# A change to a kernel

A Trainium2 kernel in raw Bass. Each change is traced through the code before it is run; then its result is given, and at the end why.

## The inputs

From the reference program:

~~~python
kernel_name = 'mk_seq_postln_d1_jaxref_r4_7e9052'
~~~

The reference program's inputs, by name, type and shape:

~~~text
L0_attn_x: float32 [8, 1024, 256]
L0_attn_Wq: float32 [256, 256]
L0_attn_bq: float32 [256]
L0_attn_Wk: float32 [256, 256]
L0_attn_bk: float32 [256]
L0_attn_Wv: float32 [256, 256]
L0_attn_bv: float32 [256]
L0_attn_Wo: float32 [256, 256]
L0_attn_bo: float32 [256]
L0_attn_gamma: float32 [256]
L0_attn_beta: float32 [256]
L0_ffn_w_gate: float32 [704, 256]
L0_ffn_w_up: float32 [704, 256]
L0_ffn_w_down: float32 [256, 704]
~~~

## The kernel

This version passes the check below. Parts that the changes do not touch are left out, as marked.

~~~python
from contextlib import ExitStack
import concourse.bass as bass
from concourse import mybir
F32 = mybir.dt.float32
F32R = mybir.dt.float32r
F16 = mybir.dt.float16
BF16 = mybir.dt.bfloat16
U16 = mybir.dt.uint16
ALU = mybir.AluOpType
ACT = mybir.ActivationFunctionType
AX = mybir.AxisListType
P = 128
BLK = 16
HD = 16
WIDE = 4 * HD
# ... lines 16 to 22 left out
def after(eng, sem, count):
    if count > 0:
        eng.wait_ge(sem, count)
def build(nc, x, Wq, bq, Wk, bk, Wv, bv, Wo, bo, gamma, beta, w_gate, w_up, w_down, out):
    B, S, D = x.shape
    I = w_gate.shape[0]
    KT = D // P
    TPB = S // P
    T = B * TPB
    NP = T // 2
    PPB = TPB // 2
    LAG = 4
    VW = D + I
    VB, VC = VW // BLK, 8
    XC = D // P
    HC = VC - XC
# ... lines 39 to 45 left out
    GC = P // BLK
    s_turned = nc.dram_tensor("scales_scratch", (GC, VC, P), F32, kind="Internal").ap()
    with ExitStack() as ctx:
        def sb(name, shape, dt=F32):
            return ctx.enter_context(nc.sbuf_tensor(name, shape, dt))
        def sem(name):
            return ctx.enter_context(nc.semaphore(name))
        resid = sb("resid", [P, T, D])
# ... lines 54 to 67 left out
        mhalf, mone, eps_k, upper = (sb(n, [P, 1]) for n in ("mhalf", "mone", "eps_k", "upper"))
# ... lines 69 to 105 left out
        vqc = [words(o, VC * P // 2) for o in (8947, 9587)]
# ... lines 107 to 112 left out
        end = T * D
# ... lines 114 to 121 left out
        wam, wsn, ws14, winv = (lnbuf[:, i * NB:(i + 1) * NB] for i in range(4))
        rows_st = lnbuf[0:2, 4 * NB:4 * NB + D + P]
        def halves(y):
            return y.bitcast(BF16).rearrange("p (n two) -> p n two", two=2)[:, :, 1]
        def blocks(a):
            return a.rearrange("p (g e) -> p g e", e=BLK)
        def each(a):
            return a.unsqueeze(2).broadcast_to([P, a.shape[1], BLK])
        def lines(a):
            return a.rearrange("p (r c) -> p r c", c=RW)
        xT_hi, xT_lo = (a[:, :].rearrange("p (k n) -> p k n", k=KT) for a in (actT_hi, actT_lo))
        vT_hi, vT_lo = (a[:, :].rearrange("p (s c n) -> p s c n", s=2, c=VC) for a in (actT_hi, actT_lo))
        def f32(a):
            return a.bitcast(F32)
        x_again, xs_again, rows_again = (resid[:, a:b, :] for a, b in ((4, 6), (6, 10), (10, 12)))
        xs_again = xs_again.rearrange("p (j k) d -> p j k d", j=2)
        BY_DMA = 12
        codes = wo_sb[:, :, :].rearrange("p k d -> p (k d)").bitcast(U16).rearrange("p (c n) -> p c n", c=VC)
        s_each = resid[:, 0:4, :].rearrange("p t d -> p (t d)").rearrange("p (c n) -> p c n", c=VC)
# ... lines 141 to 148 stand in the diff
        G_BANK, U_BANK, GU_BANK, T_BANK, AT_BANK, DN_BANK = 6, 7, 0, 4, 2, (3, 1)
        wk_in, wv_in, wq_in, wffn_in, rows_in, bv_in, bq_in, xb_in, late_in = (
            sem(n) for n in ("wk_in", "wv_in", "wq_in", "wffn_in", "rows_in", "bv_in", "bq_in", "xb_in", "late_in"))
        consts_set, small_set, cols_set, mask_s = sem("consts_set"), sem("small_set"), sem("cols_set"), sem("mask")
        watt_hi, watt_lo = sem("watt_hi"), sem("watt_lo")
        rows_zero, rows_st_s, rows_hi_s, rows_lo_s, rows_s = sem("rows_zero"), sem("rows_whole"), sem("rows_hi"), sem("rows_lo"), sem("rows_done")
        w_amax, w_nudged, w_scale_s, w_scaled, w_f16, w_half, w_rounded, w_deq = (
            sem(n) for n in ("w_amax", "w_nudged", "w_scales", "w_scaled", "w_f16", "w_half", "w_rounded", "w_deq"))
        wT_ps, wT_hi, wT_lo, wd_top, wd_low_copied = (
            sem(n) for n in ("wT_ps", "wT_hi", "wT_lo", "wd_top", "wd_low_copied"))
        x_in = [sem(f"x_in{i}") for i in range(PPB)]
        xT_ps, xT_hi_s, xT_lo_s = sem("xT_ps"), sem("xT_hi_done"), sem("xT_lo_done")
        kv_ps, k_exp, k_feat, v_s, k_sq, k_ssq, k_se, k_log, k_seed = (
            sem(n) for n in ("kv_ps", "k_exp", "k_feat", "v_done", "k_sq", "k_ssq", "k_se", "k_log", "k_seed"))
        nw_a, nw_b, nw_c, k_norm, k_hat = (sem(n) for n in ("newton_a", "newton_b", "newton_c", "k_norm", "k_hat"))
        kv_acc, kvt_s, mo_ps, mo_sb = sem("kv_acc"), sem("kvt_done"), sem("mo_ps"), sem("mo_sb")
        q_ps, q_r, q_e, q_feat = sem("q_ps"), sem("q_relu"), sem("q_exp"), sem("q_feat")
        xb_s = sem("x_plus_done")
        xs_out = [sem(f"xs_out{i}") for i in range(2)]
        xs_late_out, upper_zero, upper_set = sem("xs_late_out"), sem("upper_zero"), sem("upper_set")
        rows_again_in, x_again_in, xb_again, xs_again_out = (
            sem(n) for n in ("rows_again_in", "x_again_in", "xb_again", "xs_again_out"))
        xs_in = [sem(f"xs_in{i}") for i in range(2)]
        o_ps, y1_s, st_s, agg_s, ve_s, nm_s, pow_s, root_s, z1_s, zg_s, w1_s, x1_s, mv_set = (
            sem(n) for n in ("o_ps", "y1_done", "st_done", "aggregated", "ve_done", "nmean_done", "pow_done", "roots_done",
# ... lines 174 to 182 stand in the diff
        GU_TILES = 2 * I // P
        DW = KT * I
        NCH = NW // CW
        CH = [(c * CW, (c + 1) * CW) for c in range(NCH)]
        WG = []
        for n in range(KT):
            for k0, k1 in ((0, 4), (4, 6)):
                cols = [n * I + k * P for k in range(k0, k1)]
                WG.append((cols, wd_hi[:, k0:k1, n * P:(n + 1) * P], wd_lo[:, k0:k1, n * P:(n + 1) * P]))
        for i0, i1 in ((0, 4), (4, 8), (8, GU_TILES)):
            for k in range(KT):
                cols = [DW + i * D + k * P for i in range(i0, i1)]
                WG.append((cols, wgu_hi[:, k, i0 * P:i1 * P], wgu_lo[:, k, i0 * P:i1 * P]))
        CHUNK_STEP = [2, 4, 6, 8, 10, 12, 14, 16, 18, 19, 20]
        assert len(CHUNK_STEP) == NCH
        WG_STEP = {}
        for g, (cols, _, _) in enumerate(WG):
            ready = max([CHUNK_STEP[(max(cols) + P - 1) // CW] + 4] + [step + 1 for step in WG_STEP])
            WG_STEP[ready + (ready % PPB == 2)] = g
# ... lines 202 to 204 left out
        def wg_view(g):
            cols, hi, _ = WG[g]
            v = ps[:, wg_bank(g), 0:len(cols) * P]
            return v if len(hi.shape) == 2 else v.rearrange("p (k n) -> p k n", n=P)
        def wg_chunks(g):
            return (max(WG[g][0]) + P - 1) // CW + 1
        def chunk_at(step):
            return CHUNK_STEP.index(step) if step in CHUNK_STEP else None
        def there(t):
            return 0 <= t < T
        def pair(p):
            return 0 <= p < NP
        def joint(n):
            return there(n) or there(n - LAG)
        def by_dma(n):
            return joint(n) and n >= BY_DMA and (n - BY_DMA) % 2 == 0
        def earlier_by_dma(n):
            return max(0, (min(n, T + LAG) - BY_DMA + 1) // 2)
        def turned_on_pe(n):
            return n + 1 - earlier_by_dma(n + 1)
        def columns(n):
# ... lines 226 to 235 stand in the diff
            return p - 1 if p <= MERGE else p
        def mo_bank(b):
            return Q_BANK if b < B - 1 else KV_BANK + 1
        def at_bank(u):
            return T_BANK + u % 2 if u < 8 else (AT_BANK, T_BANK + 1)[u % 2] if u < 12 else AT_BANK
        def at_read(u):
            return u - 1 if u <= 12 else u
        def aggregated(t):
            return sum(min(max(c, 0), T) for c in (t + 9, t + 7, t - 4))
        def rooted(t):
            return t + 8
        FIRST, LAST = -9, T + 5
        SHIFT = 6
        MERGE = NP - 8
        TAIL = 12
        DEFER = NP - 4
        X_AGAIN = {17 + 6 * i: DEFER + i for i in range(NP - DEFER)}
        def x_biases_free(eng, p):
            eng.wait_ge(x_in[p % PPB], 16 * (p // PPB + 1))
# ... lines 255 to 260 left out
        def _(sp):
# ... lines 262 to 277 left out
            whole, part = I // P, I % P
            sp.dma_start(wraw[:, 0:DW].rearrange("p (n c) -> p n c", n=KT),
                         w_down.rearrange("(n p) c -> p n c", p=P)).then_inc(wffn_in, 16)
            sp.dma_start(gu[:, 0:whole, :], w_gate[0:whole * P, :].rearrange("(i p) d -> p i d", p=P)).then_inc(wffn_in, 16)
            sp.dma_start(gu[0:part, whole, :], w_gate[whole * P:I, :]).then_inc(wffn_in, 16)
            sp.dma_start(gu[part:P, whole, :], w_up[0:P - part, :]).then_inc(wffn_in, 16)
            sp.dma_start(gu[:, whole + 1:GU_TILES, :],
                         w_up[P - part:I, :].rearrange("(i p) d -> p i d", p=P)).then_inc(wffn_in, 16)
            def first(p):
                if p < DEFER:
                    sp.wait_ge(xb_s, 2 * p + 2)
                if p < MERGE:
                    sp.dma_start(x_plus[p], xs[:, p % 2, :, :, :].rearrange("p j k d -> p (j k d)")).then_inc(xs_out[p % 2], 16)
                elif p < DEFER:
                    sp.dma_start(x_plus[p], xs_late.rearrange("p j k d -> p (j k d)")).then_inc(xs_late_out, 16)
                if p + PPB < NP:
                    sp.wait_ge(xT_ps, p + 1)
                    load_x(p + PPB)
                if p in WG_STEP and WG_STEP[p] == 2 * KT - 1:
# ... lines 297 to 302 stand in the diff
                        sp.dma_start(rows_again[:, k, :], row.partition_broadcast(P)).then_inc(rows_again_in, 16)
                if t in X_AGAIN:
                    p = X_AGAIN[t]
                    b, r = p // PPB, p % PPB
                    after(sp, xb_again, 2 * (p - DEFER))
                    sp.dma_start(x_again.rearrange("p j d -> p (j d)"), x_rows[b * P:(b + 1) * P, 2 * r * D:(2 * r + 2) * D]).then_inc(x_again_in, 16)
                if t - 4 in X_AGAIN:
                    p = X_AGAIN[t - 4]
                    sp.wait_ge(xb_again, 2 * (p - DEFER) + 2)
                    sp.dma_start(x_plus[p], xs_again.rearrange("p j k d -> p (j k d)")).then_inc(xs_again_out, 16)
                if (t + 9) % 2 == 0 and pair((t + 9) // 2):
                    q = (t + 9) // 2
                    after(sp, w1_s, 2 * q - 2)
                    if q == MERGE:
                        sp.wait_ge(xs_late_out, 16 * (DEFER - MERGE))
                    if q == DEFER:
                        sp.wait_ge(xs_again_out, 16 * (NP - DEFER))
                    sp.dma_start(xs[:, q % 2, :, :, :].rearrange("p j k d -> p (j k d)"), x_plus[q]).then_inc(xs_in[q % 2], 16)
                if t % 2 == 0 and pair((t - 8) // 2):
                    r = (t - 8) // 2
# ... lines 323 to 330 stand in the diff
                sp.wait_ge(round_s, n + 1)
                sp.wait_ge(deq_s, n - 1)
                sp.dma_start_transpose(codes, vqc[n % 2].bitcast(U16)).then_inc(codes_in, 16)
            def repeat_scales(n):
                i = earlier_by_dma(n)
                sp.wait_ge(sT_s, i + 1)
                after(sp, s_each_in, 16 * i)
                whole = (VC - 1) * GC
                sp.dma_start(s_turned[:, 0:VC - 1, :].rearrange("g c t -> c g t"), sT[0:whole, :]).then_inc(sT_out, 16)
                half = GC // 2
                for k in range(2):
                    sp.dma_start(s_turned[k * half:(k + 1) * half, VC - 1, :],
                                 sT[whole:whole + half, :]).then_inc(sT_out, 16)
                sp.wait_ge(sT_out, 3 * 16 * (i + 1))
                if i == 0:
                    sp.wait_ge(r3_s, 4)
                sp.wait_ge(deq_s, n - 1)
                sp.dma_start(s_each.rearrange("p c n -> p (c n)"),
                             s_turned.rearrange("g c t -> g (c t)").unsqueeze(1).broadcast_to(
                                 [GC, BLK, VC * P])).then_inc(s_each_in, 16)
# ... lines 351 to 363 left out
        def _(pe):
            def split_product(dst, stat, mov, n, ended=True, shared=False):
                for k in range(n):
# ... lines 367 to 369 left out
                    last = nc.tensor.matmul(dst, sh, mh, start=False, stop=(ended and k == n - 1), skip_group_check=shared)
                return last
            def x_transpose(p):
# ... lines 373 to 375 left out
                for k in range(KT):
                    for jj in range(2):
                        last = nc.tensor.transpose(ps[:, X_BANK, (2 * k + jj) * P:(2 * k + jj + 1) * P],
                                                   xin[:, 2 * r + jj, k * P:(k + 1) * P], ident[:, :])
                last.then_inc(xT_ps, 1)
            def kv_project(p):
# ... lines 382 to 384 left out
                for jj in range(2):
                    bank = kv_banks(p) + jj
                    c = slice((p % PPB) * 2 * P + jj * P, (p % PPB) * 2 * P + (jj + 1) * P)
                    split_product(ps[:, bank, :], lambda k: (xT_hi[:, k, c], xT_lo[:, k, c]),
                                  lambda k: (wkv_hi[:, k, :], wkv_lo[:, k, :]), KT, ended=False, shared=True)
                    last = nc.tensor.matmul(ps[:, bank, 0:D], rows[:, D:], rows[:, 0:D], start=False, stop=True,
                                            skip_group_check=True)
                last.then_inc(kv_ps, 1)
            def kv_accumulate(p):
# ... lines 394 to 397 left out
                for jj in range(2):
                    for m in range(KT):
                        for g in range(P // WIDE):
                            c = m * P + g * WIDE
                            last = nc.tensor.matmul(ps[g * WIDE:(g + 1) * WIDE, KV_ACC, m * WIDE:(m + 1) * WIDE],
# ... lines 403 to 407 left out
                last.then_inc(kv_acc, 1)
            def q_project(u):
# ... lines 410 to 417 left out
                split_product(ps[:, Q_BANK + m, :],
                              lambda k: (wq_hi[:, k, m * P:(m + 1) * P], wq_lo[:, k, m * P:(m + 1) * P]),
                              lambda k: (xT_hi[:, k, c], xT_lo[:, k, c]), KT).then_inc(q_ps, 1)
            def kv_out(b):
# ... lines 422 to 429 left out
                for m in range(KT):
                    last = nc.tensor.matmul(ps[:, mo_bank(b), m * D:(m + 1) * D], kvt[:, m, :], wo_sb[:, m, :],
                                            start=True, stop=True)
                last.then_inc(mo_ps, 1)
            def weights_turn(g):
                pe.wait_ge(w_deq, wg_chunks(g))
                pe.wait_ge(q_feat, WG_PAIR[g] - 1)
                for i, c in enumerate(WG[g][0]):
                    last = nc.tensor.transpose(ps[:, wg_bank(g), i * P:(i + 1) * P], wraw[:, c:c + P], ident[:, :])
                last.then_inc(wT_ps, 1)
# ... lines 440 to 462 left out
            def attend(u):
# ... lines 464 to 472 left out
                for m in range(KT):
                    last = nc.tensor.matmul(ps[:, at_bank(u), 0:D], resid[:, u, m * P:(m + 1) * P], mo[:, u // TPB, m, :],
                                            start=(m == 0), stop=(m == KT - 1))
                last.then_inc(o_ps, 1)
            def gate_up(t, part):
                s = t % 2
                if part < 2:
                    if t == 0:
                        pe.wait_ge(q_feat, NP - 1 + part)
                    after(pe, h_s, 2 * t - 1)
                    c = slice(part * I, part * I + G0)
                    split_product(ps[:, (G_BANK, U_BANK)[part], :], lambda k: (vT_hi[:, s, k, :], vT_lo[:, s, k, :]),
                                  lambda k: (wgu_hi[:, k, c], wgu_lo[:, k, c]), KT).then_inc(gu_ps, 1)
                else:
                    after(pe, h_s, 2 * t)
                    tails = [w[:, :, :].rearrange("p k (w c) -> p k w c", w=2)[:, :, :, G0:I] for w in (wgu_hi, wgu_lo)]
                    split_product(ps[:, GU_BANK, 0:2 * G1].rearrange("p (w c) -> p w c", w=2),
                                  lambda k: (vT_hi[:, s, k, :], vT_lo[:, s, k, :]),
                                  lambda k: (tails[0][:, k, :, :], tails[1][:, k, :, :]), KT).then_inc(gu_ps, 1)
            def turn(n):
                c0, c1 = chunks(n)
                if n == 0:
                    pe.wait_ge(y1_s, 7)
# ... lines 496 to 502 stand in the diff
                last.then_inc(vT_ps, 1)
            def scales_turn(n):
                pe.wait_ge(scale_s, n + 1)
                pe.wait_ge(r3_s, n - 7)
# ... lines 507 to 512 stand in the diff
                if t == 0:
                    pe.wait_ge(wd_top, 1)
                    pe.wait_ge(mo_sb, B)
                dst = ps[:, DN_BANK[t % 2], 0:D]
                split_product(dst, lambda k: (vT_hi[:, s, XC + k, :], vT_lo[:, s, XC + k, :]),
                              lambda k: (wd_hi[:, k, :], wd_lo[:, k, :]), HC - 1, ended=False)
# ... lines 519 to 527 stand in the diff
                    turn(t + 1)
                if there(t):
                    gate_up(t, 2)
                if joint(t + 1) and t >= SHIFT and not by_dma(t + 1):
                    turn(t + 1)
                if by_dma(t + 3):
                    scales_turn(t + 3)
                if there(t + 9):
                    attend(t + 9)
                if there(t - LAG):
                    down(t - LAG)
            def warm_up(n):
                for i in range(n):
                    nc.tensor.transpose(ps[:, Q_BANK + 1, i % 4 * P:(i % 4 + 1) * P], ident[:, :], ident[:, :])
            pe.wait_ge(consts_set, 2)
            warm_up(10)
            for p in range(-1, MERGE + TAIL):
                first(p)
                if p >= MERGE:
                    step(FIRST + p - MERGE)
# ... lines 548 to 550 left out
        def _(act):
# ... lines 552 to 555 left out
            def x_high(p):
                act.wait_ge(xT_ps, p + 1)
                c = slice((p % PPB) * 2 * P, (p % PPB + 1) * 2 * P)
                nc.scalar.activation(xT_hi[:, :, c], ps[:, X_BANK, :].rearrange("p (k n) -> p k n", k=KT),
                                     ACT.Copy).then_inc(xT_hi_s, 1)
            def w_f16_chunk(c):
# ... lines 562 to 564 left out
                nc.scalar.activation(wqn[:, c % 2, :], halves(wy[:, c % 2, :]), ACT.Copy, scale=F16_ONE).then_inc(w_f16, 1)
                act.wait_ge(w_f16, c + 1)
                q = wqn[:, c % 2, :].bitcast(U16)
                nc.scalar.activation(q, q, ACT.Copy, bias=ROUND_HALF).then_inc(w_half, 1)
            def weights_high(g):
                act.wait_ge(wT_ps, g + 1)
                nc.scalar.activation(WG[g][1], wg_view(g), ACT.Copy).then_inc(wT_hi, 1)
            def k_seeds(p):
# ... lines 573 to 577 left out
                nc.scalar.activation(seed[:, p % 2, :], klog, ACT.Exp, scale=-0.5).then_inc(k_seed, 1)
            def q_maps(u):
# ... lines 580 to 582 left out
                nc.scalar.activation(qr, ps[:, Q_BANK + m, :], ACT.Relu, bias=bq_neg[:, m:m + 1], scale=-1.0).then_inc(q_r, 1)
                act.wait_ge(q_r, u + 1)
                after(act, q_feat, u)
                nc.scalar.activation(qe, qr, ACT.Exp, scale=-1.0).then_inc(q_e, 1)
            def k_exps(p):
# ... lines 588 to 590 left out
                nc.scalar.activation(kexp, ps[:, b:b + 2, 0:D], ACT.Exp, bias=mone[:, :]).then_inc(k_exp, 1)
# ... lines 592 to 595 left out
            def kv_out_copy(b):
                act.wait_ge(mo_ps, b + 1)
                nc.scalar.activation(mo[:, b, :, :], ps[:, mo_bank(b), :].rearrange("p (m d) -> p m d", m=KT),
                                     ACT.Copy).then_inc(mo_sb, 1)
            def first(p):
                if p == -1:
                    act.wait_ge(rows_st_s, 1)
                    nc.scalar.activation(rows_hi[:, :], rows_st, ACT.Copy).then_inc(rows_hi_s, 1)
                if pair(p + 1):
                    x_high(p + 1)
                if p == -1:
                    act.wait_ge(wk_in, 16)
                    nc.scalar.activation(wkv_hi[:, :, 0:D], wkv_st[:, :, 0:D], ACT.Copy).then_inc(watt_hi, 1)
                    act.wait_ge(wv_in, 16)
                    nc.scalar.activation(wkv_hi[:, :, D:2 * D], wkv_st[:, :, D:2 * D], ACT.Copy).then_inc(watt_hi, 1)
                    act.wait_ge(small_set, 4)
                if p == 0:
                    act.wait_ge(wq_in, 16)
                    nc.scalar.activation(wq_hi[:, :, :], wq_st, ACT.Copy).then_inc(watt_hi, 1)
# ... lines 615 to 630 left out
                    w_f16_chunk(chunk_at(p - 2))
                if p in WG_STEP:
                    weights_high(WG_STEP[p])
            def to_f16(n):
                a, b = columns(n)
                act.wait_ge(scaled, n + 1)
                after(act, round_s, n - 1)
                if by_dma(n):
                    nc.scalar.activation(vqb[n % 2][:, RN, 0:RW].bitcast(F16), halves(vy[:, n % 2, VW - RW:VW]), ACT.Copy,
                                         scale=F16_ONE)
                nc.scalar.activation(vqb[n % 2][:, a // RW:b // RW, 0:RW].bitcast(F16), lines(halves(vy[:, n % 2, a:b])),
                                     ACT.Copy, scale=F16_ONE).then_inc(f16_s, 1)
            def add_half(n):
                a, b = columns(n)
                act.wait_ge(f16_s, n + 1)
                q = vqb[n % 2][:, a // RW:b // RW + by_dma(n), 0:RW]
                nc.scalar.activation(q, q, ACT.Copy, bias=ROUND_HALF).then_inc(half_s, 1)
            def scales_copy(n):
                i = earlier_by_dma(n)
# ... lines 650 to 678 stand in the diff
                if t == 0:
                    act.wait_ge(kv_acc, NP)
                if part == 0:
                    nc.scalar.activation(gact[:, 0:G0], ps[:, G_BANK, :], ACT.Silu).then_inc(g_act, 1)
                else:
                    nc.scalar.activation(gact[:, G0:I], ps[:, GU_BANK, 0:G1], ACT.Silu).then_inc(g_act, 1)
            def ln1_apply(u, t):
                act.wait_ge(root_s, rooted(t))
                after(act, w1_s, u - 1)
                nc.scalar.activation(z1[:, u % 2, :], y1[:, u % 2, :], ACT.Identity, scale=rstd[:, t % 2, 0:1],
                                     bias=nmr[:, t % 2, 0:1]).then_inc(z1_s, 1)
            def ln2_apply(u, t):
                act.wait_ge(root_s, rooted(t))
                nc.scalar.activation(resid[:, u, :], w1[:, u % 3, :], ACT.Identity, scale=rstd[:, t % 2, 1:2],
                                     bias=nmr[:, t % 2, 1:2]).then_inc(x1_s, 1)
            def ln3_apply(u, t):
                act.wait_ge(root_s, rooted(t))
                if u == 0:
                    act.wait_ge(xs_late_out, 16 * (DEFER - MERGE))
                if u % 2 == 0:
                    after(act, stored[u // 2 % 2], u // 4 * 16)
# ... lines 700 to 705 stand in the diff
                    ln1_apply(t + 7, t)
                if there(t + 5):
# ... lines 708 to 721 stand in the diff
                    to_f16(t + 3)
                    add_half(t + 3)
            for p in range(-1, MERGE + TAIL):
                first(p)
                if p >= MERGE:
                    step(FIRST + p - MERGE)
                first_keys(p)
                if MERGE <= p < NP and joint(p - 30):
                    to_f16(p - 30)
                    add_half(p - 30)
            for t in range(FIRST + TAIL, LAST + 2):
                step(t)
        @block.vector
        def _(dve):
            nc.vector.memset(mhalf[:, :], -0.5).then_inc(small_set, 1)
            nc.vector.memset(mone[:, :], -1.0).then_inc(small_set, 1)
            nc.vector.memset(eps_k[:, :], EPS_K).then_inc(small_set, 1)
            nc.vector.memset(upper[:, :], 0.0).then_inc(upper_zero, 1)
            dve.wait_ge(upper_zero, 1)
            nc.vector.memset(upper[0:P // 2, :], 1.0).then_inc(upper_set, 1)
# ... lines 742 to 747 left out
            def x_low(p):
                dve.wait_ge(xT_hi_s, p + 1)
                c = slice((p % PPB) * 2 * P, (p % PPB + 1) * 2 * P)
                nc.vector.tensor_tensor(xT_lo[:, :, c], ps[:, X_BANK, :].rearrange("p (k n) -> p k n", k=KT),
                                        f32(xT_hi[:, :, c]), ALU.subtract).then_inc(xT_lo_s, 1)
# ... lines 753 to 768 left out
            def weights_low(g):
                dve.wait_ge(wT_hi, g + 1)
                nc.vector.tensor_tensor(WG[g][2], wg_view(g), f32(WG[g][1]), ALU.subtract).then_inc(wT_lo, 1)
# ... lines 772 to 774 left out
            def q_features(u):
                g, m = u // KT, u % KT
                dve.wait_ge(q_e, u + 1)
                nc.vector.scalar_tensor_tensor(out=resid[:, 4 * g:4 * g + 4, m * P:(m + 1) * P],
                                               in0=ps[:, Q_BANK + m, :].rearrange("p (j n) -> p j n", n=P),
# ... lines 780 to 782 left out
            def k_features(p):
# ... lines 784 to 786 left out
                nc.vector.scalar_tensor_tensor(out=kf[:, p % 2, :].rearrange("p (j c) -> p j c", j=2), in0=kexp, scalar=1.0,
                                               in1=ps[:, b:b + 2, 0:D], op0=ALU.min, op1=ALU.max).then_inc(k_feat, 1)
            def v_bias(p):
                after(dve, kv_acc, p - 2)
                b = kv_banks(p)
                nc.vector.tensor_tensor(vb[:, p % 3, :, :], ps[:, b:b + 2, D:2 * D],
# ... lines 793 to 808 left out
            def mask_heads(b):
# ... lines 810 to 812 left out
                for m in range(KT):
                    last = nc.vector.tensor_tensor(kvt[:, m, :].rearrange("p (g e) -> p g e", g=groups),
                                                   ps[:, KV_ACC, m * WIDE:(m + 1) * WIDE].unsqueeze(1).broadcast_to(
                                                       [P, groups, WIDE]),
                                                   headmask[:, :].rearrange("p (g e) -> p g e", g=groups), ALU.mult)
                last.then_inc(kvt_s, 1)
            def first(p):
                if p == -1:
                    dve.wait_ge(rows_hi_s, 1)
                    dve.wait_ge(rows_zero, 1)
                    nc.vector.tensor_tensor(rows[0:2, 0:D], rows_st[:, 0:D], f32(rows_hi[:, 0:D]),
                                            ALU.subtract).then_inc(rows_lo_s, 1)
# ... lines 825 to 829 left out
                if p == -1:
                    for i, c in enumerate((slice(0, D), slice(D, 2 * D))):
                        dve.wait_ge(watt_hi, i + 1)
                        nc.vector.tensor_tensor(wkv_lo[:, :, c], wkv_st[:, :, c], f32(wkv_hi[:, :, c]),
                                                ALU.subtract).then_inc(watt_lo, 1)
                if p == 0:
                    dve.wait_ge(watt_hi, 3)
                    nc.vector.tensor_tensor(wq_lo[:, :, :], wq_st, f32(wq_hi[:, :, :]), ALU.subtract).then_inc(watt_lo, 1)
# ... lines 838 to 861 left out
            def amax_x(n):
                dve.wait_ge(x1_s, n + 1)
                after(dve, scale_s, n - 1)
                nc.vector.tensor_reduce(am[:, n % 2, 0:XR, 0:4], resid[:, n, :].rearrange("p (r c e) -> p r c e", c=4, e=BLK),
                                        AX.X, ALU.max, apply_absolute_value=True).then_inc(am_s, 1 if there(n - LAG) else 2)
            def amax_h(n):
                dve.wait_ge(h_s, 2 * (n - LAG) + 2)
                after(dve, scale_s, n - 1)
                nc.vector.tensor_reduce(am[:, n % 2, XR:RN, 0:4],
                                        h[:, n % 2, :].rearrange("p (r c e) -> p r c e", c=4, e=BLK),
                                        AX.X, ALU.max, apply_absolute_value=True).then_inc(am_s, 1 if there(n) else 2)
            def joint_scales(n):
                s = n % 2
                a, b = columns(n)
                r = slice(a // RW, b // RW)
                g = slice(a // BLK, b // BLK)
                dve.wait_ge(am_s, 2 * n + 2)
                after(dve, scaled, n - 1)
                after(dve, deq_s, n - 3)
                four = [v.rearrange("p (r c) -> p r c", c=4) for v in (sn[:, s, g], s14[:, n % 4, g])]
                nc.vector.tensor_scalar(four[0], am[:, s, r, 0:4], NUDGE / 6.0, SCALE_MIN * NUDGE, ALU.mult,
                                        ALU.max).then_inc(sn_s, 1)
                nc.vector.tensor_scalar(four[1], am[:, s, r, 0:4], 1.0 / 6.0 / F16_ONE, SCALE_MIN / F16_ONE, ALU.mult, ALU.max)
                dve.wait_ge(sn_s, n + 1)
                nc.vector.reciprocal(inv[:, s, g], sn[:, s, g]).then_inc(scale_s, 1)
            def cut(n):
                a, b = columns(n)
                dve.wait_ge(half_s, n + 1)
                after(dve, deq_s, n - 1)
                if by_dma(n):
# ... lines 892 to 909 stand in the diff
                    dve.wait_ge(gu_ps, 3 * t + 2)
                    if there(t - 2):
                        dve.wait_ge(scaled, t + 3)
                    nc.vector.tensor_tensor(h[:, t % 2, 0:G0], gact[:, 0:G0], ps[:, U_BANK, :], ALU.mult).then_inc(h_s, 1)
                else:
                    nc.vector.tensor_tensor(h[:, t % 2, G0:I], gact[:, G0:I], ps[:, GU_BANK, G1:2 * G1],
                                            ALU.mult).then_inc(h_s, 1)
            def residual(u):
                dve.wait_ge(dn_ps, u + 1)
                after(dve, ob_s, u - 1)
                nc.vector.tensor_tensor(r3[:, u % 2, :], ps[:, DN_BANK[u % 2], 0:D], resid[:, u, :], ALU.add).then_inc(r3_s, 1)
            def ln1_sum(u):
                dve.wait_ge(o_ps, u + 1)
                dve.wait_ge(xs_in[u // 2 % 2], 16 * (u // 4 + 1))
                after(dve, z1_s, u - 1)
                nc.vector.tensor_tensor(y1[:, u % 2, :], ps[:, at_bank(u), 0:D], xs[:, u // 2 % 2, u % 2, 0, :],
                                        ALU.add).then_inc(y1_s, 1)
            def aggregate(i, t, count):
                dve.wait_ge(st_s, count)
                nc.vector.bn_aggr(mv[:, (t + 1) % 2, i, :], st[:, i, :]).then_inc(agg_s, 1)
            def step(t):
                n1, n2, n3 = there(t + 8), there(t + 6), there(t - 5)
                have = aggregated(t - 1)
                if n3:
                    residual(t - 5)
                if joint(t + 2):
                    cut(t + 2)
                if there(t + 4):
                    amax_x(t + 4)
                if n1:
                    ln1_sum(t + 8)
                if n3:
                    dve.wait_ge(r3_s, t - 4)
                    nc.vector.bn_stats(st[:, 2, :], r3[:, (t - 5) % 2, :]).then_inc(st_s, 1)
# ... lines 944 to 949 stand in the diff
                    dve.wait_ge(w1_s, t + 7)
                    nc.vector.bn_stats(st[:, 1, :], w1[:, (t + 6) % 3, :]).then_inc(st_s, 1)
                if n1 or n2 or n3:
                    after(dve, root_s, rooted(t - 1))
                if n3:
                    aggregate(2, t, have + 1)
                if n1:
# ... lines 957 to 971 stand in the diff
                    if t - 2 - kind in X_AGAIN:
                        x_biases_again(X_AGAIN[t - 2 - kind], kind)
            dve.wait_ge(rows_in, 16)
            dve.wait_ge(small_set, 4)
            nc.vector.tensor_scalar(rows_st[:, 0:D], rows_st[:, 0:D], 1.0, None, ALU.add).then_inc(rows_st_s, 1)
            for p in range(-1, MERGE + TAIL):
                first(p)
                if p >= MERGE:
                    step(FIRST + p - MERGE)
                first_keys(p)
                if MERGE <= p < NP and joint(p - 29):
                    joint_scales(p - 29)
            for t in range(FIRST + TAIL, LAST + 1):
                step(t)
        @block.gpsimd
        def _(pool):
            nc.gpsimd.memset(ident[:, :], 0.0).then_inc(consts_set, 1)
            pool.wait_ge(consts_set, 1)
            nc.gpsimd.affine_select(out=ident[:, :], in_=ident[:, :], compare_op=ALU.not_equal, fill=1.0, base=0,
# ... lines 991 to 1030 left out
            def x_biases(p):
# ... lines 1032 to 1034 left out
                for kind, row in enumerate((bo_b, beta_b)):
# ... lines 1036 to 1050 left out
            def roots(t):
# ... lines 1052 to 1055 left out
                after(pool, z1_s, min(t + 6, T))
                after(pool, x1_s, min(t + 4, T))
# ... lines 1058 to 1066 left out
            def over_scales(n):
                s = n % 2
                pool.wait_ge(scale_s, n + 1)
                after(pool, f16_s, n - 1)
                if n < 2:
                    pool.wait_ge(xT_ps, NP - 3 + 2 * n)
                if there(n - LAG):
                    last = nc.gpsimd.tensor_tensor(blocks(vy[:, s, D:VW]), blocks(h[:, s, :]), each(inv[:, s, D // BLK:VB]),
                                                   ALU.mult)
                if there(n):
                    last = nc.gpsimd.tensor_tensor(blocks(vy[:, s, 0:D]), blocks(resid[:, n, :]), each(inv[:, s, 0:D // BLK]),
                                                   ALU.mult)
                last.then_inc(scaled, 1)
            def ln1_affine(u):
                pool.wait_ge(z1_s, u + 1)
                nc.gpsimd.tensor_tensor(z1[:, u % 2, :], z1[:, u % 2, :], gamma_b[:, :], ALU.mult).then_inc(zg_s, 1)
                pool.wait_ge(zg_s, u + 1)
                pool.wait_ge(xs_in[u // 2 % 2], 16 * (u // 4 + 1))
                after(pool, x1_s, u - 2)
                nc.gpsimd.tensor_tensor(w1[:, u % 3, :], z1[:, u % 2, :], xs[:, u // 2 % 2, u % 2, 1, :],
                                        ALU.add).then_inc(w1_s, 1)
            def dequantise_turned(n):
# ... lines 1089 to 1095 stand in the diff
                a, b = columns(n)
                pool.wait_ge(round_s, n + 1)
                after(pool, vT_ps, turned_on_pe(n - 2))
                if there(n - LAG):
                    t0 = VW - P // 2
                    nc.gpsimd.tensor_tensor(blocks(va[:, (n + 1) % 2, VW:VC * P]), blocks(vqc[n % 2].bitcast(F16)[:, t0:VW]),
                                            each(s14[:, n % 4, t0 // BLK:VB]), ALU.mult)
                nc.gpsimd.tensor_tensor(blocks(va[:, (n + 1) % 2, a:b]), blocks(vqc[n % 2].bitcast(F16)[:, a:b]),
                                        each(s14[:, n % 4, a // BLK:b // BLK]), ALU.mult).then_inc(deq_s, 1)
            def step(t):
                if t == FIRST + 2:
                    pool.wait_ge(late_in, 2 * 16)
                if by_dma(t + 1):
                    dequantise_turned(t + 1)
                elif joint(t + 1) and t > SHIFT:
                    dequantise(t + 1)
                if joint(t + 3):
                    over_scales(t + 3)
                if there(t + 7):
                    ln1_affine(t + 7)
                if joint(t + 2) and t < SHIFT:
# ... lines 1117 to 1145 left out
~~~

## The check

Each version is built for the chip and then run in the instruction-level simulator with its race detector on. The run must end, and the outputs must be finite and agree with the reference within bounds. A version can fail by a data race, a semaphore race, a deadlock, NaN or inf, wrong values, a read of memory that it has not written, or a refusal by the build. The simulator fills memory that was never written with NaN and refuses most reads of bytes that still belong to an earlier tile.

## Change 1, to the kernel above

~~~diff
--- before.py
+++ after.py
@@ -141,8 +141,7 @@
         def v_turned(n):
             return va[:, (n + 1) % 2, :].rearrange("p (c n) -> p c n", c=VC)
         ps = ctx.enter_context(nc.psum_tensor("banks", [P, 8, 512], F32))
-        def v_in_banks(a):
-            return ps[:, 4:6, :].rearrange("p b (c n) -> p (b c) n", n=P)[:, a:VC, :]
+        v_ps = ps[:, 4:6, :].rearrange("p b (c n) -> p (b c) n", n=P)
         def scales_bank(n):
             return DN_BANK[n % 2]
         X_BANK, KV_ACC, KV_BANK, Q_BANK = 0, 1, 2, 6
@@ -174,9 +173,9 @@
                              "z1_done", "zg_done", "w1_done", "x1_done", "mv_set"))
         am_s, sn_s, scale_s, scaled, f16_s, half_s, round_s, deq_s = (
             sem(n) for n in ("amax", "nudged", "scales", "scaled", "f16", "half", "rounded", "dequantised"))
-        vT_ps, vT_hi_s, vT_lo_s = sem("vT_ps"), sem("vT_hi"), sem("vT_lo")
+        vT_ps, x_hi_s, x_lo_s, h_hi_s, h_lo_s = (sem(n) for n in ("vT_ps", "x_hi", "x_lo", "h_hi", "h_lo"))
         sT_ps, sT_s, sT_out, codes_in = (sem(n) for n in ("scales_turned", "scales_copied", "scales_out", "codes_in"))
-        v_ps, s_each_in = sem("v_in_banks"), sem("scales_in")
+        x_ps, h_ps, s_each_in = sem("x_in_banks"), sem("h_in_banks"), sem("scales_in")
         gu_ps, g_act, h_s = sem("gu_ps"), sem("g_act"), sem("h_done")
         dn_ps, r3_s, ob_s = sem("dn_ps"), sem("r3_done"), sem("ob_done")
         stored = [sem(f"stored{i}") for i in range(2)]
@@ -226,10 +225,8 @@
             return 0 if there(n) else D, VW if there(n - LAG) else D
         def chunks(n):
             return 0 if there(n) else XC, VC if there(n - LAG) else XC
-        def bank_chunks(n):
-            c0, c1 = chunks(n)
-            return [(ps[:, T_BANK + a // 4, a % 4 * P:(a % 4 + b - a) * P].rearrange("p (k n) -> p k n", n=P), a, b)
-                    for a, b in ((c0, min(c1, 4)), (4, c1)) if a < b]
+        def h_parts(n):
+            return max(0, min(n, T + LAG - 1) - LAG + 1)
         def kv_banks(p):
             return KV_BANK + 2 * (p % 2) if p < MERGE else KV_BANK
         def kv_read(p):
@@ -297,6 +294,8 @@
                     sp.wait_ge(wT_lo, 2 * KT)
                     sp.dma_start(f32(wd_lo[P // 2:P, HC - 1, :]), f32(wd_lo[0:P // 2, HC - 1, :])).then_inc(wd_low_copied, 16)
             def step(t):
+                if by_dma(t + 2):
+                    turn_codes(t + 2)
                 if t == min(X_AGAIN):
                     sp.wait_ge(r3_s, 12)
                     for k, row in enumerate((bo, beta)):
@@ -323,8 +322,6 @@
                     sp.wait_ge(ob_s, 2 * r + 2)
                     sp.dma_start(out_rows[r // PPB * P:(r // PPB + 1) * P, r % PPB * 2 * D:(r % PPB + 1) * 2 * D],
                                  ob[:, r % 2, :, :].rearrange("p j d -> p (j d)")).then_inc(stored[r % 2], 16)
-                if by_dma(t + 2):
-                    turn_codes(t + 2)
                 if by_dma(t + 3):
                     repeat_scales(t + 3)
             def turn_codes(n):
@@ -496,7 +493,8 @@
                 if n == LAG:
                     pe.wait_ge(y1_s, 12)
                 pe.wait_ge(deq_s, n + 1)
-                after(pe, vT_lo_s, n)
+                after(pe, x_lo_s, min(n, T))
+                after(pe, h_lo_s, h_parts(n - 1))
                 for c in range(c0, c1):
                     last = nc.tensor.transpose(ps[:, T_BANK + c // 4, (c % 4) * P:(c % 4 + 1) * P],
                                                va[:, (n + 1) % 2, c * P:(c + 1) * P], ident[:, :])
@@ -507,6 +505,7 @@
                 nc.tensor.transpose(ps[0:VB, scales_bank(n), 0:P], s14[:, n % 4, :], ident[:, :]).then_inc(sT_ps, 1)
             def down(t):
                 s = (t + LAG) % 2
+                pe.wait_ge(h_lo_s, h_parts(t + LAG))
                 after(pe, r3_s, t - 1)
                 if by_dma(t + LAG + 2):
                     pe.wait_ge(sT_s, earlier_by_dma(t + LAG + 2) + 1)
@@ -519,9 +518,8 @@
                 nc.tensor.matmul(dst, vT_lo[:, s, VC - 1, :], wd_lo[:, HC - 1, :], start=False, stop=False)
                 nc.tensor.matmul(dst, vT_hi[:, s, VC - 1, :], wd_hi[:, HC - 1, :], start=False, stop=True).then_inc(dn_ps, 1)
             def step(t):
-                if joint(t):
-                    pe.wait_ge(vT_lo_s, t + 1)
                 if there(t):
+                    pe.wait_ge(x_lo_s, t + 1)
                     gate_up(t, 0)
                     gate_up(t, 1)
                 if joint(t + 1) and t < SHIFT:
@@ -650,29 +648,34 @@
                 act.wait_ge(sT_ps, i + 1)
                 after(act, sT_out, 3 * 16 * i)
                 nc.scalar.activation(sT[:, :], ps[0:VB, scales_bank(n), 0:P], ACT.Copy).then_inc(sT_s, 1)
-            def high_turned(n):
-                act.wait_ge(deq_s, n + 1)
-                if there(n - 2):
+            def high_x(n):
+                if by_dma(n):
+                    act.wait_ge(deq_s, n + 1)
                     act.wait_ge(gu_ps, 3 * n - 3)
-                act.wait_ge(dn_ps, n - 1 - LAG)
-                a, v = chunks(n)[0], v_turned(n)
-                nc.scalar.activation(vT_hi[:, n % 2, a:VC - 1, :], v[:, a:VC - 1, :], ACT.Copy).then_inc(vT_hi_s, 1)
-                nc.scalar.activation(vT_hi[:, n % 2, VC - 1, :], v[:, VC - 1, :], ACT.Copy,
-                                     scale=upper[:, :]).then_inc(vT_hi_s, 1)
-                act.wait_ge(vT_lo_s, n)
-                nc.scalar.activation(v_in_banks(a), v[:, a:VC, :], ACT.Copy).then_inc(v_ps, 1)
-            def high(n):
-                act.wait_ge(vT_ps, turned_on_pe(n))
-                parts = bank_chunks(n)
-                for view, a, b in parts:
-                    whole = min(b, VC - 1)
-                    last = nc.scalar.activation(vT_hi[:, n % 2, a:whole, :], view[:, 0:whole - a, :], ACT.Copy)
-                    if n == LAG:
-                        act.wait_ge(upper_set, 1)
-                    if b == VC:
-                        last = nc.scalar.activation(vT_hi[:, n % 2, whole, :], view[:, whole - a, :], ACT.Copy,
-                                                    scale=upper[:, :])
-                    last.then_inc(vT_hi_s, 3 - len(parts))
+                else:
+                    act.wait_ge(vT_ps, turned_on_pe(n))
+                source = v_turned(n) if by_dma(n) else v_ps
+                nc.scalar.activation(vT_hi[:, n % 2, 0:XC, :], source[:, 0:XC, :], ACT.Copy).then_inc(x_hi_s, 1)
+                if by_dma(n):
+                    act.wait_ge(x_lo_s, n)
+                    act.wait_ge(h_lo_s, h_parts(n - 1))
+                    nc.scalar.activation(v_ps[:, 0:XC, :], source[:, 0:XC, :], ACT.Copy).then_inc(x_ps, 1)
+            def high_h(n):
+                if by_dma(n):
+                    act.wait_ge(deq_s, n + 1)
+                    act.wait_ge(dn_ps, n - 1 - LAG)
+                else:
+                    act.wait_ge(vT_ps, turned_on_pe(n))
+                source = v_turned(n) if by_dma(n) else v_ps
+                nc.scalar.activation(vT_hi[:, n % 2, XC:VC - 1, :], source[:, XC:VC - 1, :], ACT.Copy)
+                if n == LAG:
+                    act.wait_ge(upper_set, 1)
+                nc.scalar.activation(vT_hi[:, n % 2, VC - 1, :], source[:, VC - 1, :], ACT.Copy,
+                                     scale=upper[:, :]).then_inc(h_hi_s, 1)
+                if by_dma(n):
+                    act.wait_ge(x_lo_s, min(n, T))
+                    act.wait_ge(h_lo_s, h_parts(n - 1))
+                    nc.scalar.activation(v_ps[:, XC:VC, :], source[:, XC:VC, :], ACT.Copy).then_inc(h_ps, 1)
             def silu(t, part):
                 act.wait_ge(gu_ps, 3 * t + (1, 3)[part])
                 after(act, h_s, 2 * t + part - 1)
@@ -700,6 +703,8 @@
                 nc.scalar.activation(ob[:, u // 2 % 2, u % 2, :], r3[:, u % 2, :], ACT.Identity, scale=rstd[:, t % 2, 2:3],
                                      bias=nmr[:, t % 2, 2:3]).then_inc(ob_s, 1)
             def step(t):
+                if there(t - LAG):
+                    high_h(t)
                 if there(t):
                     silu(t, 0)
                 if there(t + 7):
@@ -708,14 +713,12 @@
                     ln2_apply(t + 5, t)
                 if there(t - 6):
                     ln3_apply(t - 6, t)
-                if joint(t + 1) and t < SHIFT:
-                    high(t + 1)
+                if there(t + 1) and t < SHIFT:
+                    high_x(t + 1)
                 if there(t):
                     silu(t, 1)
-                if by_dma(t + 1):
-                    high_turned(t + 1)
-                elif joint(t + 1) and t >= SHIFT:
-                    high(t + 1)
+                if there(t + 1) and t >= SHIFT:
+                    high_x(t + 1)
                 if by_dma(t + 3):
                     scales_copy(t + 3)
                 if joint(t + 3) and not pair(t + 33):
@@ -892,18 +895,18 @@
                     b = VC * P
                 nc.vector.tensor_scalar(lines(vqc[n % 2].bitcast(U16)[:, a:b]), vqb[n % 2][:, a // RW:b // RW, 0:RW],
                                         ROUND_MASK, None, ALU.bitwise_and).then_inc(round_s, 1)
-            def low(n):
-                parts = bank_chunks(n)
-                for i, (view, a, b) in enumerate(parts):
-                    dve.wait_ge(vT_hi_s, 2 * n + 1 + i)
-                    last = nc.vector.tensor_tensor(vT_lo[:, n % 2, a:b, :], view, f32(vT_hi[:, n % 2, a:b, :]), ALU.subtract)
-                last.then_inc(vT_lo_s, 1)
-            def low_turned(n):
-                a = chunks(n)[0]
-                dve.wait_ge(vT_hi_s, 2 * n + 2)
-                dve.wait_ge(v_ps, earlier_by_dma(n) + 1)
-                nc.vector.tensor_tensor(vT_lo[:, n % 2, a:VC, :], v_in_banks(a), f32(vT_hi[:, n % 2, a:VC, :]),
-                                        ALU.subtract).then_inc(vT_lo_s, 1)
+            def low_x(n):
+                dve.wait_ge(x_hi_s, n + 1)
+                if by_dma(n):
+                    dve.wait_ge(x_ps, earlier_by_dma(n) + 1)
+                nc.vector.tensor_tensor(vT_lo[:, n % 2, 0:XC, :], v_ps[:, 0:XC, :], f32(vT_hi[:, n % 2, 0:XC, :]),
+                                        ALU.subtract).then_inc(x_lo_s, 1)
+            def low_h(n):
+                dve.wait_ge(h_hi_s, h_parts(n))
+                if by_dma(n):
+                    dve.wait_ge(h_ps, earlier_by_dma(n) + 1)
+                nc.vector.tensor_tensor(vT_lo[:, n % 2, XC:VC, :], v_ps[:, XC:VC, :], f32(vT_hi[:, n % 2, XC:VC, :]),
+                                        ALU.subtract).then_inc(h_lo_s, 1)
             def gated(t, part):
                 dve.wait_ge(g_act, 2 * t + part + 1)
                 if part == 0:
@@ -944,6 +947,8 @@
                 if n1:
                     dve.wait_ge(y1_s, t + 9)
                     nc.vector.bn_stats(st[:, 0, :], y1[:, (t + 8) % 2, :]).then_inc(st_s, 1)
+                if there(t - LAG):
+                    low_h(t)
                 if there(t):
                     gated(t, 0)
                 if n2:
@@ -957,15 +962,13 @@
                     aggregate(0, t, have + n3 + 1)
                 if n2:
                     aggregate(1, t, have + n3 + n1 + 1)
-                if joint(t + 1) and t < SHIFT:
-                    low(t + 1)
+                if there(t + 1) and t < SHIFT:
+                    low_x(t + 1)
                 if there(t):
                     gated(t, 1)
                     amax_h(t + 4)
-                if by_dma(t + 1):
-                    low_turned(t + 1)
-                elif joint(t + 1) and t >= SHIFT:
-                    low(t + 1)
+                if there(t + 1) and t >= SHIFT:
+                    low_x(t + 1)
                 if joint(t + 4) and not pair(t + 33):
                     joint_scales(t + 4)
                 for kind in range(2):
@@ -1089,7 +1092,8 @@
                 i, a = earlier_by_dma(n), chunks(n)[0]
                 pool.wait_ge(codes_in, 16 * (i + 1))
                 pool.wait_ge(s_each_in, 16 * (i + 1))
-                pool.wait_ge(vT_lo_s, n - 1)
+                pool.wait_ge(x_lo_s, min(n - 1, T))
+                pool.wait_ge(h_lo_s, h_parts(n - 2))
                 nc.gpsimd.tensor_tensor(v_turned(n)[:, a:VC, :], codes[:, a:VC, :].bitcast(F16), s_each[:, a:VC, :],
                                         ALU.mult).then_inc(deq_s, 1)
             def dequantise(n):
~~~

### Trace

1. The hunks in diff order.
   - `v_in_banks(a)` becomes the view `v_ps` over banks 4 and 5, in eight 128-column chunks.
   - Semaphores `vT_hi_s, vT_lo_s` and the old `v_ps` go. `x_hi_s, x_lo_s, h_hi_s, h_lo_s, x_ps, h_ps` come.
   - `bank_chunks` goes and `h_parts(n)` comes.
   - In SP `step`, `turn_codes(t + 2)` moves to the front.
   - PE `turn`, `down` and `step` wait on the new semaphores.
   - ACT splits `high`/`high_turned` into `high_x` (chunks 0 to XC) and `high_h` (XC to VC). `high_h(t)` opens step t, and `high_x(t + 1)` keeps the old place.
   - DVE is split the same way into `low_x` and `low_h`.
   - Pool `dequantise_turned` waits on both low semaphores.

2. Names and sizes. `v_ps` was a semaphore name assigned after the views; that assignment is now `x_ps, h_ps, s_each_in`, so the view is not shadowed. Three semaphores leave and six arrive, and the printed list stays below the 256 on the core, of which some are reserved. With KT chunks of `xT` filling one bank, D = 256 and XC = 2. VC = 8, so chunks 0-3 lie in bank 4 and 4-7 in bank 5. The x part is bank 4, columns 0-255; the h part is bank 4, columns 256-511, plus all of bank 5.

3. Does `h_parts` count right? `h_parts(n)` is n-3, clipped to 0 below n = 4 and to T at n = T+3. At n = 4 it is 1, at 12 it is 9, at T+3 it is T. `low_h` runs once for each n from 4 to T+3, so `h_lo_s` matches.

4. Can the moved `turn_codes` block SP? `by_dma(t + 2)` makes t even. `X_AGAIN` keys are 17 + 6i and those plus 4, all odd; xs loads need t odd; `repeat_scales(t + 3)` needs t odd. At even t only the output store shares the step. `turn_codes(14)` at t = 12 waits `round_s` 15, from `cut(14)` in DVE step 12, and `deq_s` 13, from Pool step 11. `ln1_sum(20)` in that DVE step needs the xs pair 10, loaded at t = 11. The store waits `ob_s` on `ln3_apply` of step t-1, so nothing returns to SP's own step. No cycle shows.

5. Does the new ordering deadlock PE, ACT and DVE? At step 12, ACT `high_h(12)` needs `deq_s` 13 and `dn_ps` 7, that is `down(6)`, from PE step 10. DVE `low_h(12)` follows `residual(7)`, `cut(14)`, `amax_x(16)` and `ln1_sum(20)`, whose PE sources are in step 11. PE `turn(13)` waits `h_lo_s` 9, from `low_h(12)`, and `down(8)` waits the same value. `gate_up(12, 0)` waits only `x_lo_s` 13. At n = 4 the same chain runs with `h_lo_s` 1, and `turn(5)` waits for `low_h(4)`. At n = T+3, `high_h` waits `x_lo_s` T and `down(T-1)` waits `h_lo_s` T, all reachable.

6. Are vT slots protected on rewrite? For `by_dma(n)` the x part waits `gu_ps` 3n-3, covering all three parts of `gate_up(n-2)`. The h part waits `dn_ps` n-5, covering `down(n-6)`, the last h reader of that slot. On the PE path `turn(n)` follows `down(n-6)` and `gate_up(n-2)` in the PE queue; the Trainium skill states that matmuls complete in program order, so `vT_ps` covers those reads.

7. Is `va` protected? `dequantise_turned(n)` reuses the slot of n-2. It waits `x_lo_s` min(n-1, T) and `h_lo_s` `h_parts(n-2)`, so `low_x(n-2)` and `low_h(n-2)` are done. For a turned n-2, those lows waited on `x_ps` and `h_ps`, incremented by the last ACT reads of `va`; for n = 12 the PE had already read it. Closed.

8. Same bytes of `v_ps`. `turn(n)` waits `x_lo_s` min(n, T) and `h_lo_s` `h_parts(n-1)`, so every read of the earlier values is over. `high_x(n)` on the DMA path waits `x_lo_s` n and the same `h_lo_s`. `low_x`/`low_h` wait `x_hi_s`/`h_hi_s` and, for DMA, `x_ps`/`h_ps` at `earlier_by_dma(n) + 1`; one increment is made per turned n. Byte for byte, the accesses are ordered.

9. Same bank, other columns. Is `low_x(n)` over before ACT touches the rest of bank 4 in `high_h(n)`? For n = 12, ACT step 11 runs `high_x(12)`, which writes chunks 0-1 and increments `x_ps`. DVE step 11 runs `low_x(12)`, which reads bank 4, columns 0-255, and increments `x_lo_s` to 13. ACT goes on to `to_f16(14)`, `add_half(14)` and `high_h(12)`, which ends with `nc.scalar.activation(v_ps[:, XC:VC, :], ...)`, a write of bank 4, columns 256-511. The waits before it are `x_lo_s` min(12, T) = 12 and `h_lo_s` `h_parts(11)` = 8. `x_lo_s` 12 means `low_x(0)` to `low_x(11)`; `h_lo_s` 8 is `low_h(11)`, earlier in DVE step 11 than `low_x(12)`. Neither covers `low_x(12)`.

10. Does another wait cover it? `to_f16(14)` waits `scaled` 15, whose chain goes to `joint_scales(14)` in DVE step 10, and `round_s` 13, `cut(12)` in step 10. `add_half` waits on ACT's own `f16_s`. `high_h(12)` also waits `deq_s` 13, already needed by `high_x(12)`, and `dn_ps` 7. PE's `gate_up(12)` does wait `x_lo_s` 13, but ACT reads `gu_ps` for it only in `silu(12, 0)`, after `high_h(12)`. Nothing orders the pair. The removed `high_turned` made one write of all chunks before a single `v_ps` increment, so `low_turned` could not start until ACT had left both banks.

11. The PE path has a read beside a read: `high_h(n)` reads chunks 2-3 of bank 4 while `low_x(n)` may read chunks 0-1, for n = 4 on. The removed `high`/`low` pair incremented per bank, so DVE read bank 4 only after ACT had moved to bank 5.

12. Is the overlap illegal? The Trainium skill's PSUM page says that ScalarE and VectorE accesses to one bank and quadrant collide, disjoint columns included, and asks for guarding by bank. All 128 partitions are used on both sides, so quadrants do not separate them.

13. Operands. ACT and DVE write F32-sized words and each DVE subtract has one PSUM input. `upper_set` is awaited at n == LAG before its first use. Nothing refuses here.

14. Weighing. Values, counts and same-byte orders hold, and no cycle appears. The one fault is bank 4 shared by ACT and DVE: the unordered write against `low_x(n)` for turned n, with the read pair behind it. It depends on whether the detector works by bank, so a pass remains possible. The forecast is a PSUM bank conflict.

Verdict before the run: it fails with a data race (chance of passing: 44 in 100).

### Result

The version failed with a data race.

~~~text
PsumBankConflict: PSUM bank conflict (core 0): Activation READ(banks) and the earlier DVE READ(banks) both use PSUM bank 4, partitions 0-31, and nothing orders them: the earlier instruction is DVE instruction #367 and engine Activation is only synchronized with DVE instructions through #361.
Prior Instruction I-8993 : DVE TensorTensor wait:S[x_hi]>=5 out=[dt.float32r@actT_lo_set:[[2048, 128], [1, 256]]] in=[dt.float32@banks_set+2048:[[4096, 128], [1, 256]], dt.float32@actT_hi_set:[[2048, 128], [1, 256]]] op=AluOpType.subtract  update:S[x_lo]++1
Current Instruction I-6407 : ACT Activation wait:S[vT_ps]>=5 out=[dt.float32r@actT_hi_set+256:[[2048, 128], [1, 640]]] in=[dt.float32@banks_set+2304:[[4096, 128], [1, 640]], 0, 1, 0] func=ActivationFunctionType.Copy 
~~~

## Trying a fix

Step 11 found this: x_hi>=5 marks DVE I-8993 as low_x(4), 256 columns of bank 4; vT_ps>=5 and 640 columns mark ACT I-6407 as high_h(4). Waiting for x_lo_s of min(n + 1, T) before either path's reads also cures step 9's write.

~~~diff
--- before.py
+++ after.py
@@ -662,4 +662,5 @@
                     nc.scalar.activation(v_ps[:, 0:XC, :], source[:, 0:XC, :], ACT.Copy).then_inc(x_ps, 1)
             def high_h(n):
+                act.wait_ge(x_lo_s, min(n + 1, T))
                 if by_dma(n):
                     act.wait_ge(deq_s, n + 1)
@@ -674,5 +675,4 @@
                                      scale=upper[:, :]).then_inc(h_hi_s, 1)
                 if by_dma(n):
-                    act.wait_ge(x_lo_s, min(n, T))
                     act.wait_ge(h_lo_s, h_parts(n - 1))
                     nc.scalar.activation(v_ps[:, XC:VC, :], source[:, XC:VC, :], ACT.Copy).then_inc(h_ps, 1)
~~~

The wait puts low_x(n) before all of high_h(n), and turn(n + 1) already waits for low_h(n), so banks 4 and 5 pass in order between ACT, DVE and PE. The new risk is a cycle, but low_x(n) lies in DVE step n-1 and needs ACT work no later than step n-1; for n >= T the count T is reached. A left-out line or a fault behind this one remains possible. Chance of passing: 88 in 100.

The patched version passed the check.

The run confirms that `high_h(n)` after `low_x(n)` passes the check; the patched version was not run on a chip. It cures the fault and keeps the split. It gives up the overlap of `low_x(n)` with `high_h(n)`, more than turned n needs: there the `vT_hi` activations read `va`. The forecast's "turn(n + 1) already waits for low_h(n)" fails for turned n + 1, where the ACT writes to `v_ps` wait instead.

## Why change 1 failed

The rule that decides is in the Trainium skill's PSUM page: ScalarE and VectorE need ordering on one bank and quadrant, two reads in disjoint columns included.

In the original kernel `high` incremented `vT_hi_s` once per bank part and `low` waited `2 * n + 1 + i`, so DVE entered bank 4 only after ACT had left it. By that page a chip raises a collision error and mostly returns wrong data where the reads overlap; this version was not run on one.

The trace in hindsight. The forecast was right. Step 11 names the reported pair, "`high_h(n)` reads chunks 2-3 of bank 4 while `low_x(n)` may read chunks 0-1"; step 12 supplies the rule.

Step 14 misorders: "with the read pair behind it". The read pair is met at n = 4, the first turned n is 12.

Step 5: "At n = T+3, `high_h` waits `x_lo_s` T" is false of the failing version. T = 2·NP is even, so T+3 is odd, `by_dma` is false and the wait is on `vT_ps`. Also "`gate_up(12, 0)` waits only `x_lo_s` 13" omits `h_s` 23.

Step 8's "one increment is made per turned n" is false for `x_ps` at the turned n = T and T + 2. There neither `high_x` nor `low_x` runs, so no wait goes short.

Steps 9 and 10 leave out `scales_copy(14)`, which ACT runs between `high_x(12)` and `to_f16(14)`. Its `sT_ps` wait leads to `joint_scales(14)` and `residual(6)`, both before `low_x(12)` in the DVE queue, so their finding stands.

The result settles that the checker does not go by column within a bank and counts two reads as a conflict; it names bank 4, partitions 0-31. The turned-n write of steps 9 and 10 was a second, likely fault that no run reported alone; the patched version's wait at the head of `high_h` orders it too.

To carry over. When one ScalarE pass and one VectorE pass over PSUM are each split in two, recheck every cross pair by bank and 32-partition quadrant, not by column, reads against reads included, where a half of one engine may now run beside the other half of the other.
